# Moving the PE transposes of h from the shared `pt` bank into spare columns of the `pq` banks, with the PE waits around them rearranged

A Trainium2 kernel in raw Bass, reviewed for correctness before it was run.

## The reference

~~~python
import numpy as np
import jax
import jax.numpy as jnp
def _softmax(x, axis=-1):
    return jax.nn.softmax(x, axis=axis)
def _gelu(x):
    return jax.nn.gelu(x, approximate=True)
def _silu(x):
    return jax.nn.silu(x)
def _sigmoid(x):
    return jax.nn.sigmoid(x)
def _layernorm(x, axis=-1, eps=1e-05):
    m = jnp.mean(x, axis=axis, keepdims=True)
    v = jnp.var(x, axis=axis, keepdims=True)
    return (x - m) / jnp.sqrt(v + eps)
def _scatter_add(tgt, idx, src, axis=0):
    return tgt.at[idx].add(src)
def _segment_sum(src, seg, n):
    return jax.ops.segment_sum(src, seg, n)
kernel_name = 'mk_dlrm_tower_d1_rec_r8_ab68e7'
def setup_inputs(seed: int=0):
    np.random.seed(seed)
    _w = jnp.asarray
    def _rec_inputs():
        import jax
        import jax.numpy as jnp
        _tk = jax.random.key(seed)
        dense_ctx = jax.random.normal(jax.random.fold_in(_tk, 190), (2048, 16), jnp.float32)
        ids = jnp.stack([jax.random.randint(jax.random.fold_in(_tk, 200 + f), (2048,), 0, v, jnp.int32) for f, v in enumerate([1000, 125000, 12500, 125000, 12500, 12500, 1000, 12500, 1250, 125000, 1000, 125000, 1250, 1000, 125000, 1250, 12500, 1000, 125000, 1250, 12500, 125000, 12500, 125000, 1000, 1000, 1250, 125000, 1000, 12500, 125000, 125000, 125000, 125000, 12500, 12500, 12500, 12500, 1250])], axis=1)
        tbl_0 = 0.05 * jax.random.normal(jax.random.fold_in(_tk, 500 + 0), (1000, 16), jnp.float32)
        tbl_1 = 0.05 * jax.random.normal(jax.random.fold_in(_tk, 500 + 1), (125000, 16), jnp.float32)
        tbl_2 = 0.05 * jax.random.normal(jax.random.fold_in(_tk, 500 + 2), (12500, 16), jnp.float32)
        tbl_3 = 0.05 * jax.random.normal(jax.random.fold_in(_tk, 500 + 3), (125000, 16), jnp.float32)
        tbl_4 = 0.05 * jax.random.normal(jax.random.fold_in(_tk, 500 + 4), (12500, 16), jnp.float32)
        tbl_5 = 0.05 * jax.random.normal(jax.random.fold_in(_tk, 500 + 5), (12500, 16), jnp.float32)
        tbl_6 = 0.05 * jax.random.normal(jax.random.fold_in(_tk, 500 + 6), (1000, 16), jnp.float32)
        tbl_7 = 0.05 * jax.random.normal(jax.random.fold_in(_tk, 500 + 7), (12500, 16), jnp.float32)
        tbl_8 = 0.05 * jax.random.normal(jax.random.fold_in(_tk, 500 + 8), (1250, 16), jnp.float32)
        tbl_9 = 0.05 * jax.random.normal(jax.random.fold_in(_tk, 500 + 9), (125000, 16), jnp.float32)
        tbl_10 = 0.05 * jax.random.normal(jax.random.fold_in(_tk, 500 + 10), (1000, 16), jnp.float32)
        tbl_11 = 0.05 * jax.random.normal(jax.random.fold_in(_tk, 500 + 11), (125000, 16), jnp.float32)
        tbl_12 = 0.05 * jax.random.normal(jax.random.fold_in(_tk, 500 + 12), (1250, 16), jnp.float32)
        tbl_13 = 0.05 * jax.random.normal(jax.random.fold_in(_tk, 500 + 13), (1000, 16), jnp.float32)
        tbl_14 = 0.05 * jax.random.normal(jax.random.fold_in(_tk, 500 + 14), (125000, 16), jnp.float32)
        tbl_15 = 0.05 * jax.random.normal(jax.random.fold_in(_tk, 500 + 15), (1250, 16), jnp.float32)
        tbl_16 = 0.05 * jax.random.normal(jax.random.fold_in(_tk, 500 + 16), (12500, 16), jnp.float32)
        tbl_17 = 0.05 * jax.random.normal(jax.random.fold_in(_tk, 500 + 17), (1000, 16), jnp.float32)
        tbl_18 = 0.05 * jax.random.normal(jax.random.fold_in(_tk, 500 + 18), (125000, 16), jnp.float32)
        tbl_19 = 0.05 * jax.random.normal(jax.random.fold_in(_tk, 500 + 19), (1250, 16), jnp.float32)
        tbl_20 = 0.05 * jax.random.normal(jax.random.fold_in(_tk, 500 + 20), (12500, 16), jnp.float32)
        tbl_21 = 0.05 * jax.random.normal(jax.random.fold_in(_tk, 500 + 21), (125000, 16), jnp.float32)
        tbl_22 = 0.05 * jax.random.normal(jax.random.fold_in(_tk, 500 + 22), (12500, 16), jnp.float32)
        tbl_23 = 0.05 * jax.random.normal(jax.random.fold_in(_tk, 500 + 23), (125000, 16), jnp.float32)
        tbl_24 = 0.05 * jax.random.normal(jax.random.fold_in(_tk, 500 + 24), (1000, 16), jnp.float32)
        tbl_25 = 0.05 * jax.random.normal(jax.random.fold_in(_tk, 500 + 25), (1000, 16), jnp.float32)
        tbl_26 = 0.05 * jax.random.normal(jax.random.fold_in(_tk, 500 + 26), (1250, 16), jnp.float32)
        tbl_27 = 0.05 * jax.random.normal(jax.random.fold_in(_tk, 500 + 27), (125000, 16), jnp.float32)
        tbl_28 = 0.05 * jax.random.normal(jax.random.fold_in(_tk, 500 + 28), (1000, 16), jnp.float32)
        tbl_29 = 0.05 * jax.random.normal(jax.random.fold_in(_tk, 500 + 29), (12500, 16), jnp.float32)
        tbl_30 = 0.05 * jax.random.normal(jax.random.fold_in(_tk, 500 + 30), (125000, 16), jnp.float32)
        tbl_31 = 0.05 * jax.random.normal(jax.random.fold_in(_tk, 500 + 31), (125000, 16), jnp.float32)
        tbl_32 = 0.05 * jax.random.normal(jax.random.fold_in(_tk, 500 + 32), (125000, 16), jnp.float32)
        tbl_33 = 0.05 * jax.random.normal(jax.random.fold_in(_tk, 500 + 33), (125000, 16), jnp.float32)
        tbl_34 = 0.05 * jax.random.normal(jax.random.fold_in(_tk, 500 + 34), (12500, 16), jnp.float32)
        tbl_35 = 0.05 * jax.random.normal(jax.random.fold_in(_tk, 500 + 35), (12500, 16), jnp.float32)
        tbl_36 = 0.05 * jax.random.normal(jax.random.fold_in(_tk, 500 + 36), (12500, 16), jnp.float32)
        tbl_37 = 0.05 * jax.random.normal(jax.random.fold_in(_tk, 500 + 37), (12500, 16), jnp.float32)
        tbl_38 = 0.05 * jax.random.normal(jax.random.fold_in(_tk, 500 + 38), (1250, 16), jnp.float32)
        _rk = jax.random.fold_in(_tk, 7)
        W_top1 = 0.0606339 * jax.random.normal(jax.random.fold_in(_tk, 801), (272, 512), jnp.float32)
        W_top2 = 0.0441942 * jax.random.normal(jax.random.fold_in(_tk, 802), (512, 256), jnp.float32)
        W_top3 = 0.0625 * jax.random.normal(jax.random.fold_in(_tk, 803), (256, 1), jnp.float32)
        b_top1 = jnp.zeros((512,), jnp.float32)
        b_top2 = jnp.zeros((256,), jnp.float32)
        return (dense_ctx, ids, tbl_0, tbl_1, tbl_2, tbl_3, tbl_4, tbl_5, tbl_6, tbl_7, tbl_8, tbl_9, tbl_10, tbl_11, tbl_12, tbl_13, tbl_14, tbl_15, tbl_16, tbl_17, tbl_18, tbl_19, tbl_20, tbl_21, tbl_22, tbl_23, tbl_24, tbl_25, tbl_26, tbl_27, tbl_28, tbl_29, tbl_30, tbl_31, tbl_32, tbl_33, tbl_34, tbl_35, tbl_36, tbl_37, tbl_38, W_top1, b_top1, W_top2, b_top2, W_top3)
    dense_ctx, ids, tbl_0, tbl_1, tbl_2, tbl_3, tbl_4, tbl_5, tbl_6, tbl_7, tbl_8, tbl_9, tbl_10, tbl_11, tbl_12, tbl_13, tbl_14, tbl_15, tbl_16, tbl_17, tbl_18, tbl_19, tbl_20, tbl_21, tbl_22, tbl_23, tbl_24, tbl_25, tbl_26, tbl_27, tbl_28, tbl_29, tbl_30, tbl_31, tbl_32, tbl_33, tbl_34, tbl_35, tbl_36, tbl_37, tbl_38, W_top1, b_top1, W_top2, b_top2, W_top3 = _rec_inputs()
    def _L0_rec_setup():
        import jax, jax.numpy as jnp
        import numpy as np
        B, F0, D = (256, 39, 16)
        H1, H2 = (128, 128)
        key = jax.random.key(seed)
        k1, k2, k3 = jax.random.split(key, 3)
        x = jax.random.normal(k1, (B, F0, D), dtype=jnp.float32)
        def xavier(k, out_c, in_c):
            bound = np.sqrt(6.0 / (in_c + out_c)).astype(np.float32)
            return jax.random.uniform(k, (out_c, in_c, 1), dtype=jnp.float32, minval=-bound, maxval=bound)
        W0 = xavier(k2, H1, F0 * F0)
        W1 = xavier(k3, H2, F0 * H1)
        return {'input': x, 'W0': W0, 'W1': W1}
    _L0_rec_all = _L0_rec_setup()
    _L0_rec_in = {k: v for k, v in _L0_rec_all.items() if k in ('W0', 'W1')}
    del _L0_rec_all
    return {'dense_ctx': dense_ctx, 'ids': ids, 'tbl_0': tbl_0, 'tbl_1': tbl_1, 'tbl_2': tbl_2, 'tbl_3': tbl_3, 'tbl_4': tbl_4, 'tbl_5': tbl_5, 'tbl_6': tbl_6, 'tbl_7': tbl_7, 'tbl_8': tbl_8, 'tbl_9': tbl_9, 'tbl_10': tbl_10, 'tbl_11': tbl_11, 'tbl_12': tbl_12, 'tbl_13': tbl_13, 'tbl_14': tbl_14, 'tbl_15': tbl_15, 'tbl_16': tbl_16, 'tbl_17': tbl_17, 'tbl_18': tbl_18, 'tbl_19': tbl_19, 'tbl_20': tbl_20, 'tbl_21': tbl_21, 'tbl_22': tbl_22, 'tbl_23': tbl_23, 'tbl_24': tbl_24, 'tbl_25': tbl_25, 'tbl_26': tbl_26, 'tbl_27': tbl_27, 'tbl_28': tbl_28, 'tbl_29': tbl_29, 'tbl_30': tbl_30, 'tbl_31': tbl_31, 'tbl_32': tbl_32, 'tbl_33': tbl_33, 'tbl_34': tbl_34, 'tbl_35': tbl_35, 'tbl_36': tbl_36, 'tbl_37': tbl_37, 'tbl_38': tbl_38, 'W_top1': W_top1, 'b_top1': b_top1, 'W_top2': W_top2, 'b_top2': b_top2, 'W_top3': W_top3, 'L0_rec_W0': _L0_rec_in['W0'], 'L0_rec_W1': _L0_rec_in['W1']}
def reference(dense_ctx, ids, tbl_0, tbl_1, tbl_2, tbl_3, tbl_4, tbl_5, tbl_6, tbl_7, tbl_8, tbl_9, tbl_10, tbl_11, tbl_12, tbl_13, tbl_14, tbl_15, tbl_16, tbl_17, tbl_18, tbl_19, tbl_20, tbl_21, tbl_22, tbl_23, tbl_24, tbl_25, tbl_26, tbl_27, tbl_28, tbl_29, tbl_30, tbl_31, tbl_32, tbl_33, tbl_34, tbl_35, tbl_36, tbl_37, tbl_38, W_top1, b_top1, W_top2, b_top2, W_top3, L0_rec_W0, L0_rec_W1):
    import jax
    import jax.numpy as jnp
    def _L0_rec_ref(input, W0, W1):
        import jax, jax.numpy as jnp
        import numpy as np
        B, F0, D = (256, 39, 16)
        H1, H2 = (128, 128)
        x0 = input
        h = input
        outs = []
        for W in (W0, W1):
            Hout, P, _ = W.shape
            Hk = h.shape[1]
            Wr = W[:, :, 0].reshape(Hout, x0.shape[1], Hk)
            h = jnp.einsum('bfd,bqd,hfq->bhd', x0, h, Wr)
            outs.append(h)
        result = jnp.concatenate(outs, axis=1)
        return jnp.sum(result, axis=2)
    e = jnp.stack([tbl_0[ids[:, 0]], tbl_1[ids[:, 1]], tbl_2[ids[:, 2]], tbl_3[ids[:, 3]], tbl_4[ids[:, 4]], tbl_5[ids[:, 5]], tbl_6[ids[:, 6]], tbl_7[ids[:, 7]], tbl_8[ids[:, 8]], tbl_9[ids[:, 9]], tbl_10[ids[:, 10]], tbl_11[ids[:, 11]], tbl_12[ids[:, 12]], tbl_13[ids[:, 13]], tbl_14[ids[:, 14]], tbl_15[ids[:, 15]], tbl_16[ids[:, 16]], tbl_17[ids[:, 17]], tbl_18[ids[:, 18]], tbl_19[ids[:, 19]], tbl_20[ids[:, 20]], tbl_21[ids[:, 21]], tbl_22[ids[:, 22]], tbl_23[ids[:, 23]], tbl_24[ids[:, 24]], tbl_25[ids[:, 25]], tbl_26[ids[:, 26]], tbl_27[ids[:, 27]], tbl_28[ids[:, 28]], tbl_29[ids[:, 29]], tbl_30[ids[:, 30]], tbl_31[ids[:, 31]], tbl_32[ids[:, 32]], tbl_33[ids[:, 33]], tbl_34[ids[:, 34]], tbl_35[ids[:, 35]], tbl_36[ids[:, 36]], tbl_37[ids[:, 37]], tbl_38[ids[:, 38]]], axis=1)
    z = _L0_rec_ref(e, L0_rec_W0, L0_rec_W1)
    z = z.reshape(z.shape[0], -1)
    h = jnp.concatenate([z, dense_ctx], axis=1)
    h = jnp.maximum(h @ W_top1 + b_top1, 0.0)
    h = jnp.maximum(h @ W_top2 + b_top2, 0.0)
    y = h @ W_top3
    return y
_drawn_inputs = setup_inputs
def setup_inputs(seed=0):
    import zlib
    import numpy as np
    out = dict(_drawn_inputs(seed))
    spreads = {'b_top1': (0.0, 0.1), 'b_top2': (0.0, 0.1)}
    factors = {'tbl_0': 6.636,
     'tbl_1': 6.228,
     'tbl_2': 6.754,
     'tbl_3': 6.776,
     'tbl_4': 6.91,
     'tbl_5': 7.015,
     'tbl_6': 6.94,
     'tbl_7': 6.977,
     'tbl_8': 7.103,
     'tbl_9': 6.764,
     'tbl_10': 6.862,
     'tbl_11': 6.521,
     'tbl_12': 7.128,
     'tbl_13': 6.965,
     'tbl_14': 6.949,
     'tbl_15': 7.218,
     'tbl_16': 6.395,
     'tbl_17': 7.507,
     'tbl_18': 6.739,
     'tbl_19': 7.306,
     'tbl_20': 6.742,
     'tbl_21': 7.336,
     'tbl_22': 7.208,
     'tbl_23': 7.008,
     'tbl_24': 6.304,
     'tbl_25': 6.853,
     'tbl_26': 6.538,
     'tbl_27': 7.089,
     'tbl_28': 6.824,
     'tbl_29': 6.888,
     'tbl_30': 6.721,
     'tbl_31': 6.556,
     'tbl_32': 6.72,
     'tbl_33': 6.695,
     'tbl_34': 7.028,
     'tbl_35': 6.741,
     'tbl_36': 7.251,
     'tbl_37': 6.433,
     'tbl_38': 7.03,
     'L0_rec_W1': 8.0}
    for name, (base, spread) in spreads.items():
        noise = np.random.default_rng([zlib.crc32(name.encode()), seed]).standard_normal(out[name].shape)
        drawn = base * np.exp(spread * noise) if base else spread * noise
        out[name] = jnp.asarray(drawn.astype(out[name].dtype))
    for name, factor in factors.items():
        out[name] = (out[name] * factor).astype(out[name].dtype)
    return out
~~~

## The kernel before

This version passed the check below.

~~~python
import concourse.bass as bass
from concourse import mybir
from contextlib import ExitStack
B, F, D = 2048, 39, 16
H = 128
P = 128
F1 = F + 1
PARTS = 3
SH = 3
R = SH * F
NSHIFT = (F + 1) // 2
J = -(-NSHIFT // SH)
TILES = B // P
NB = 512
BPT = P * D // NB
CHUNKS = TILES * BPT
BB = NB // D
C4 = NB // P
QR = 4
QP = P // QR
QB = QP // D
LOADS = ((0, 1), (11, 2), (0, 3), (17, 3), (16, 0))
NL = len(LOADS)
GROUPS = (((0, 2), (0, 3)), ((0, 1), (0, 4)), ((1, 2), (1, 3)), ((1, 4),))
PAIR_OPS = len(GROUPS)
USES = tuple(max(e for e in range(PAIR_OPS) if any(n in ab for ab in GROUPS[e])) + 1 for n in range(NL))
SROWS = F + max(max(b, b + q * (SH - 1)) for b, q in LOADS)
SPLIT = (0, 1, 2, 4, 5, 6)
FULL = (3,)
SPLIT_OP = (0, 0, 1, 1, 2, 2)
FULL_OP = (3,)
NS, NF = len(SPLIT), len(FULL)
ROUNDS = ((0, 2), (2, 4), (4, 6))
NH = len(ROUNDS)
ROUND_OF = (0, 0, 1, 1, 2, 2)
M1, M2 = 4, 2
DK = D + 1
KS = 2 * 32 + DK
SMALL = 1000
NO = 8
NG = F - NO
NR = 8
NA = SMALL // NR
OG = 4
BATCH = (0, 10, 20, 26, NG)
NE = len(BATCH) - 1
STORE_AFTER = ((), (0,), (1,), (2, 3))
STORE_LATE = ((), (), (0,), (1, 2, 3))
STORE_EARLY = ((), (0, 1), (2, 3), ())
WR = 16 * (1 + NE + sum(f < SROWS - F for f in BATCH))
def build(nc, ids, ids_small, ids_small_t, tables, small, w0a, w0b, w1t, wt1, wt2, wt3, b2, dstack, consts, out):
    f32, f32r, bf16, i32 = mybir.dt.float32, mybir.dt.float32r, mybir.dt.bfloat16, mybir.dt.int32
    ALU, ACT, AX = mybir.AluOpType, mybir.ActivationFunctionType, mybir.AxisListType
    with ExitStack() as ctx:
        def sb(name, shape, dt=f32):
            return ctx.enter_context(nc.sbuf_tensor(name, shape, dt))
        def pb(name, shape, dt=f32):
            return ctx.enter_context(nc.psum_tensor(name, shape, dt))
        def sem(name):
            return ctx.enter_context(nc.semaphore(name))
        scratch = nc.dram_tensor("shifted", (2, SROWS, P * D), f32).ap()
        fieldwise = nc.dram_tensor("fieldwise", (2, P, D * F), f32).ap()
        blocks = nc.dram_tensor("blocks", (TILES, NO * P), bf16).ap()
        idx = sb("idx", [P, TILES, NG], i32)
        rows = sb("rows", [P, 2, F, D])
        turned = sb("turned", [P, D, F])
        sh = sb("sh", [R, 2, NL, NB])
        pairs = sb("pairs", [R, 2, NF, NB])
        raws = sb("raws", [R, NS, NB])
        pairs_hi = sb("pairs_hi", [R, 2, NS, NB], f32r)
        pairs_lo = sb("pairs_lo", [R, 2, NS, NB], f32r)
        h_sb = sb("h_sb", [H, NB])
        hT = sb("hT", [P, C4, H])
        xd = sb("xd", [P, 2, D, QB, F1])
        g_sb = sb("g_sb", [H, F1, P])
        w0 = sb("w0", [R, NF, H])
        w0_hi = sb("w0_hi", [R, NS, H], f32r)
        w0_lo = sb("w0_lo", [R, NS, H], f32r)
        tabs = sb("tabs", [NA, NO, PARTS, P], bf16)
        blk = sb("blk", [NA, NO * P], bf16)
        oneh = sb("oneh", [NA, NO * P], bf16)
        sel = sb("sel", [P, OG, NR, D])
        inblk = sb("inblk", [P, TILES, NO, NR], bf16)
        w1 = sb("w1", [H, F, H])
        wt1_sb = sb("wt1_sb", [P, 2, M1 * P])
        ds = sb("ds", [KS, B], f32r)
        wds = sb("wds", [KS, M1 * P], f32r)
        wt2_sb = sb("wt2_sb", [P, M1, M2 * P])
        wt3_sb = sb("wt3_sb", [P, M2])
        b2_sb = sb("b2_sb", [P, M2])
        z = sb("z", [H, 2, P])
        u1 = sb("u1", [P, M1, P])
        u2 = sb("u2", [P, M2, P])
        y = sb("y", [1, 2, P])
        OI, OM, OA = 0, P, P + QB
        OR = OA + 1
        cst = sb("cst", [P, OR + NR])
        ident = cst[:, OI:OI + P]
        own = cst[:, OM:OM + QB]
        w0x = sh[:, 0, :, :].rearrange("r a b -> r (a b)")[:, 0:2 * J * H].rearrange("r (u j h) -> r u j h", u=2, j=J)
        w0s = sh[:, 1, 0:2, :].rearrange("r a b -> r (a b)")[:, 0:NS * H].rearrange("r (j h) -> r j h", j=NS)
        small_t = raws[0:TILES, 0:2, :].rearrange("t a b -> t (a b)").bitcast(i32)
        block_t = raws[0:TILES, 2:4, :].rearrange("t a b -> t (a b)").bitcast(i32)
        small_ids = g_sb[:, 36, :].bitcast(i32)
        in_ids = g_sb[:, 37, :].bitcast(i32)
        in_f = g_sb[:, 38, :]
        traw = g_sb[0:NA, 20:28, :]
        tres = g_sb[0:NA, 28:36, :]
        raw = g_sb[0:KS, 0:(B + M1 * P) // P, :].rearrange("k a b -> k (a b)")
        pc = pb("pc", [P, NB])
        pt = pb("pt", [P, NB])
        ph = pb("ph", [H, 2, NB])
        pq = pb("pq", [P, 4, NB])
        first = (pq[:, 1, :], pq[:, 3, :])
        TURN = J * BPT
        s_ids = [sem("s_ids0"), sem("s_ids1")]
        s_gather = [[sem(f"s_gather{p}_{e}") for e in range(NE)] for p in range(2)]
        s_const, s_w0, s_w1, s_mlpw = sem("s_const"), sem("s_w0"), sem("s_w1"), sem("s_mlpw")
        s_dense = sem("s_dense")
        s_setup = sem("s_setup")
        s_turned, s_field = sem("s_turned"), sem("s_field")
        s_wr = sem("s_wr")
        s_sh = [[sem(f"s_sh{b}_{n}") for n in range(NL)] for b in range(2)]
        s_pairs, s_main = sem("s_pairs"), sem("s_main")
        s_hi, s_lo = sem("s_hi"), sem("s_lo")
        s_h, s_hTp, s_hT = sem("s_h"), sem("s_hTp"), sem("s_hT")
        s_xd = [sem("s_xd0"), sem("s_xd1")]
        s_g, s_ga = sem("s_g"), sem("s_ga")
        s_z2, s_z1c, s_z2c = sem("s_z2"), sem("s_z1c"), sem("s_z2c")
        s_mlp, s_act = sem("s_mlp"), sem("s_act")
        s_out = [sem("s_out0"), sem("s_out1")]
        s_small, s_tab, s_blocks, s_blk = sem("s_small"), sem("s_tab"), sem("s_blocks"), sem("s_blk")
        s_oneh, s_cand, s_sel, s_off = sem("s_oneh"), sem("s_cand"), sem("s_sel"), sem("s_off")
        block = ctx.enter_context(nc.Block())
        @block.sync
        def _(sp):
            def load_blocks(t):
                if t:
                    sp.wait_ge(s_oneh, t)
                src = bass.AP(blocks.tensor, t * NO * P, [[0, NA], [1, NO * P]])
                sp.dma_start(blk[:, :], src).then_inc(s_blk, 16)
            def store(t, r0, f0, n):
                dst = scratch[t % 2, r0:r0 + n, :].rearrange("f (b d) -> b f d", d=D)
                sp.dma_start(dst, rows[:, t % 2, f0:f0 + n, :]).then_inc(s_wr, 16)
            def store_gathered(t, e):
                f0, n = BATCH[e], BATCH[e + 1] - BATCH[e]
                sp.wait_ge(s_gather[t % 2][e], 16 * n * (t // 2 + 1))
                store(t, f0, f0, n)
                if f0 < SROWS - F:
                    store(t, F + f0, f0, min(n, SROWS - F - f0))
            def store_picked(t):
                sp.wait_ge(s_off, 2 * t + 2)
                store(t, NG, NG, NO)
            def load_shifted(k, n):
                if k >= CHUNKS:
                    return
                t, c = k // BPT, k % BPT
                if c == 0 and n == 0:
                    sp.wait_ge(s_wr, WR * (t + 1))
                if k >= 2:
                    sp.wait_ge(s_pairs, PAIR_OPS * (k - 2) + USES[n])
                b, q = LOADS[n]
                src = bass.AP(scratch.tensor, (t % 2 * SROWS + b) * P * D + c * NB, [[P * D, F], [q * P * D, SH], [1, NB]])
                sp.dma_start(sh[:, k % 2, n, :], src).then_inc(s_sh[k % 2][n], 16)
            def store_fields(t):
                sp.wait_ge(s_turned, t + 1)
                sp.dma_start(fieldwise[t % 2, :, :], turned.rearrange("b d f -> b (d f)")).then_inc(s_field, 16)
            def load_fields(t):
                sp.wait_ge(s_field, 16 * t + 16)
                if t >= 2:
                    sp.wait_ge(s_g, BPT * (t - 1))
                for r in range(QR):
                    for b in range(QB):
                        p0 = r * QP + b * D
                        src = bass.AP(fieldwise.tensor, (t % 2 * P * D + p0) * F, [[F, D], [P * F, D], [1, F]])
                        sp.dma_start(xd[p0:p0 + D, t % 2, :, b, 0:F], src).then_inc(s_xd[t % 2], 16)
            sp.dma_start(idx[:, 0, :], ids[:, 0, :]).then_inc(s_ids[0], 16)
            sp.dma_start(small_t, ids_small_t[:, :]).then_inc(s_small, 16)
            sp.dma_start(small_ids, ids_small[:, :]).then_inc(s_small, 16)
            sp.dma_start(cst[:, :], consts[:, :]).then_inc(s_const, 16)
            for o in range(NO):
                sp.dma_start(traw[:, o, :], small[o].rearrange("(a r) d -> a (r d)", r=NR)).then_inc(s_tab, 16)
            sp.wait_ge(s_setup, 2)
            sp.dma_start(blocks[:, :], oneh[0:TILES, :]).then_inc(s_blocks, 16)
            sp.dma_start(idx[:, 1:TILES, :], ids[:, 1:TILES, :]).then_inc(s_ids[1], 16)
            sp.wait_ge(s_blocks, 16)
            load_blocks(0)
            sp.dma_start(w0x[:, 0, :, :], w0a[:, :, :]).then_inc(s_w0, 16)
            sp.dma_start(w0x[:, 1, :, :], w0b[:, :, :]).then_inc(s_w0, 16)
            sp.dma_start(raw, dstack[:, :]).then_inc(s_dense, 16)
            load_blocks(1)
            load_blocks(2)
            store_picked(0)
            for e in range(NE):
                store_gathered(0, e)
            sp.wait_ge(s_setup, 16)
            load_shifted(0, 0)
            for t in range(TILES):
                for c in range(BPT):
                    k = BPT * t + c
                    for n in (2, 3, 1, 4):
                        load_shifted(k, n)
                    if c == BPT - 1 and t + 3 < TILES:
                        load_blocks(t + 3)
                    if t + 1 < TILES:
                        for e in (STORE_EARLY if t >= 2 else STORE_LATE if t else STORE_AFTER)[c]:
                            store_gathered(t + 1, e)
                        if c == (BPT - 2 if t >= 2 else BPT - 1):
                            store_picked(t + 1)
                    load_shifted(k + 1, 0)
                    if c == 1:
                        store_fields(t)
                    if c == 2:
                        load_fields(t)
        @block.gpsimd
        def _(pool):
            for t in range(TILES):
                p = t % 2
                if t < 2:
                    pool.wait_ge(s_ids[t], 16)
                else:
                    pool.wait_ge(s_turned, t - 1)
                    pool.wait_ge(s_wr, WR * (t - 1))
                for f in range(NG):
                    product = TURN * (t - 2) - TURN // 2 + TURN * f // NG
                    if product > 0:
                        pool.wait_ge(s_main, product)
                    done = s_gather[p][max(e for e in range(NE) if BATCH[e] <= f)]
                    pool.indirect_dma_start(rows[:, p, f, :], None, tables[f][:, :],
                                            bass.IndirectOffsetOnAxis(ap=idx[:, t, f:f + 1], axis=0)
                                            ).then_inc(done, 16)
        @block.tensor
        def _(pe):
            def candidates(t, half, q):
                pe.wait_ge(s_oneh, t + 1)
                for o in range(OG):
                    n = OG * half + o
                    for a in range(PARTS):
                        last = nc.tensor.matmul(q[:, o * P:(o + 1) * P], oneh[:, n * P:(n + 1) * P], tabs[:, n, a, :],
                                                start=a == 0, stop=a == PARTS - 1)
                last.then_inc(s_cand, 1)
            def transpose_h(k):
                pe.wait_ge(s_h, k + 1)
                for g in range(C4):
                    last = nc.tensor.transpose(pt[:, g * P:(g + 1) * P], h_sb[:, g * P:(g + 1) * P], ident)
                last.then_inc(s_hTp, 1)
            def contract(k):
                t, c = k // BPT, k % BPT
                pe.wait_ge(s_hT, k + 1)
                if c == 0:
                    pe.wait_ge(s_xd[t % 2], 16 * QR * QB * (t // 2 + 1))
                for g in range(C4):
                    for r in range(QR):
                        s = slice(r * QP, (r + 1) * QP)
                        o = pq[:, r, 0:C4 * QB * F1].rearrange("q (f g b) -> q g b f", g=C4, b=QB)[:, g, :, :]
                        last = nc.tensor.matmul(o, hT[s, g, :], xd[s, t % 2, c * C4 + g, :, :], start=True, stop=True)
                last.then_inc(s_g, 1)
            def main(k, j):
                start, stop, o = j == 0, j == J - 1, ph[:, k % 2, :]
                if j in SPLIT:
                    n = SPLIT.index(j)
                    pe.wait_ge(s_lo, NH * k + ROUND_OF[n] + 1)
                    hi, lo = pairs_hi[:, k % 2, n, :], pairs_lo[:, k % 2, n, :]
                    nc.tensor.matmul(o, w0_hi[:, n, :], hi, start=start, stop=False)
                    nc.tensor.matmul(o, w0_lo[:, n, :], hi, start=False, stop=False)
                    last = nc.tensor.matmul(o, w0_hi[:, n, :], lo, start=False, stop=stop)
                else:
                    n = FULL.index(j)
                    pe.wait_ge(s_pairs, PAIR_OPS * k + FULL_OP[n] + 1)
                    last = nc.tensor.matmul(o, w0[:, n, :], pairs[:, k % 2, n, :], start=start, stop=stop)
                last.then_inc(s_main, 1)
            def cin2(t):
                pe.wait_ge(s_ga, BPT * (t + 1))
                for f in range(F):
                    last = nc.tensor.matmul(pt[:, 0:P], w1[:, f, :], g_sb[:, f, :], start=f == 0, stop=f == F - 1)
                last.then_inc(s_z2, 1)
            def mlp(t, part):
                if part == 0:
                    pe.wait_ge(s_z1c, t + 1)
                    pe.wait_ge(s_z2c, t + 1)
                    for m in range(M1):
                        o, w = pt[:, m * P:(m + 1) * P], slice(m * P, (m + 1) * P)
                        nc.tensor.matmul(o, wt1_sb[:, 0, w], z[:, 0, :], start=True, stop=False)
                        nc.tensor.matmul(o, wds[:, w], ds[:, t * P:(t + 1) * P], start=False, stop=False)
                        last = nc.tensor.matmul(o, wt1_sb[:, 1, w], z[:, 1, :], start=False, stop=True)
                elif part == 1:
                    pe.wait_ge(s_act, 3 * t + 1)
                    for e in range(M2):
                        for a in range(M1):
                            last = nc.tensor.matmul(pt[:, e * P:(e + 1) * P], wt2_sb[:, a, e * P:(e + 1) * P],
                                                    u1[:, a, :], start=a == 0, stop=a == M1 - 1)
                else:
                    pe.wait_ge(s_act, 3 * t + 2)
                    for a in range(M2):
                        last = nc.tensor.matmul(pt[0:1, 0:P], wt3_sb[:, a:a + 1], u2[:, a, :],
                                                start=a == 0, stop=a == M2 - 1)
                last.then_inc(s_mlp, 1)
            def top_read(k):
                t, cc = k // BPT, k % BPT
                if cc == 0 and t >= 2:
                    pe.wait_ge(s_act, 3 * (t - 2) + 3)
                if cc == 1 and t:
                    pe.wait_ge(s_z2c, t)
                if cc >= 2 and t:
                    pe.wait_ge(s_act, 3 * (t - 1) + cc - 1)
            def slot(k):
                t, cc = k // BPT, k % BPT
                if k >= 2:
                    pe.wait_ge(s_h, k - 1)
                main(k, 0)
                main(k, 1)
                main(k, 2)
                if k:
                    top_read(k - 1)
                    transpose_h(k - 1)
                if cc == 1 and t + 2 < TILES:
                    candidates(t + 2, 0, pc)
                if cc == 2 and t + 2 < TILES:
                    pe.wait_ge(s_sel, 2 * (t + 2) + 1)
                    candidates(t + 2, 1, pc)
                main(k, 3)
                main(k, 4)
                main(k, 5)
                main(k, 6)
                if k:
                    pe.wait_ge(s_hT, k)
                if cc == 0 and t >= 2:
                    mlp(t - 2, 2)
                if cc == 1 and t:
                    cin2(t - 1)
                if cc >= 2 and t:
                    mlp(t - 1, cc - 2)
                if k:
                    if k >= 2:
                        pe.wait_ge(s_ga, k - 1)
                    contract(k - 1)
            pe.wait_ge(s_setup, 9)
            for t in range(2):
                for half in range(2):
                    if t:
                        pe.wait_ge(s_sel, half + 1)
                    candidates(t, half, first[half])
            pe.wait_ge(s_sel, 4)
            pe.wait_ge(s_setup, 20)
            for k in range(CHUNKS):
                if k == BPT:
                    pe.wait_ge(s_w1, 16)
                    pe.wait_ge(s_mlpw, 16 * 4)
                slot(k)
            k, t = CHUNKS - 1, TILES - 1
            top_read(k)
            transpose_h(k)
            pe.wait_ge(s_ga, k)
            contract(k)
            mlp(t - 1, 2)
            pe.wait_ge(s_act, 3 * t)
            cin2(t)
            for part in range(3):
                mlp(t, part)
        @block.scalar
        def _(act):
            def copy(o, i):
                return nc.scalar.activation(o, i, ACT.Copy)
            def turn(t):
                for e in range(NE):
                    act.wait_ge(s_gather[t % 2][e], 16 * (BATCH[e + 1] - BATCH[e]) * (t // 2 + 1))
                if t:
                    act.wait_ge(s_field, 16 * t)
                act.wait_ge(s_off, 2 * t + 2)
                copy(turned[:, :, :], rows[:, t % 2, :, :].rearrange("b f d -> b d f")).then_inc(s_turned, 1)
            def high(k, e):
                if k >= CHUNKS:
                    return
                n0, n1 = ROUNDS[e]
                act.wait_ge(s_pairs, PAIR_OPS * k + SPLIT_OP[n0] + 1)
                if k >= 2:
                    act.wait_ge(s_main, J * (k - 2) + SPLIT[n1 - 1] + 1)
                copy(pairs_hi[:, k % 2, n0:n1, :], raws[:, n0:n1, :]).then_inc(s_hi, 1)
            def copy_h(k):
                act.wait_ge(s_main, J * k + J)
                if k:
                    act.wait_ge(s_hTp, k)
                copy(h_sb[:, :], ph[:, k % 2, :]).then_inc(s_h, 1)
            def copy_hT(k):
                act.wait_ge(s_hTp, k + 1)
                if k:
                    act.wait_ge(s_g, k)
                copy(hT[:, :, :], pt.rearrange("p (g q) -> p g q", g=C4)).then_inc(s_hT, 1)
            def copy_g(k):
                t, c = k // BPT, k % BPT
                act.wait_ge(s_g, k + 1)
                if c == 0 and t:
                    act.wait_ge(s_z1c, t)
                    act.wait_ge(s_z2, t)
                copy(g_sb[:, :, c * BB:(c + 1) * BB].rearrange("q f (r x) -> q r f x", r=QR),
                     pq[:, :, 0:C4 * QB * F1].rearrange("q r (f x) -> q r f x", f=F1)).then_inc(s_ga, 1)
            def copy_z1(t):
                act.wait_ge(s_ga, BPT * (t + 1))
                copy(z[:, 0, :], g_sb[:, F, :]).then_inc(s_z1c, 1)
            def copy_z2(t):
                act.wait_ge(s_z2, t + 1)
                copy(z[:, 1, :], pt[:, 0:P]).then_inc(s_z2c, 1)
            def mlp_out(t, part):
                act.wait_ge(s_mlp, 3 * t + part + 1)
                if part == 0:
                    last = nc.scalar.activation(u1.rearrange("p m b -> p (m b)"), pt[:, :], ACT.Relu)
                elif part == 1:
                    for e in range(M2):
                        last = nc.scalar.activation(u2[:, e, :], pt[:, e * P:(e + 1) * P], ACT.Relu,
                                                    bias=b2_sb[:, e:e + 1])
                else:
                    if t >= 2:
                        act.wait_ge(s_out[t % 2], 16 * (t // 2))
                    last = copy(y[:, t % 2, :], pt[0:1, 0:P])
                last.then_inc(s_act, 1)
                if part == 2:
                    act.wait_ge(s_act, 3 * t + 3)
                    act.dma_start(out[t * P:(t + 1) * P, :].rearrange("b a -> a b"), y[:, t % 2, :]).then_inc(s_out[t % 2], 16)
            def top_out(k):
                t, cc = k // BPT, k % BPT
                if cc == 0 and t >= 2:
                    mlp_out(t - 2, 2)
                if cc == 1 and t:
                    copy_z2(t - 1)
                if cc >= 2 and t:
                    mlp_out(t - 1, cc - 2)
            def slot(k):
                t, cc = k // BPT, k % BPT
                if k:
                    copy_h(k - 1)
                if cc == 2:
                    high(k + 1, 0)
                if k:
                    top_out(k - 1)
                if k >= 2:
                    copy_g(k - 2)
                if cc == 1 and t:
                    copy_z1(t - 1)
                if k == BPT - 1:
                    copy_hT(k - 1)
                if cc != 2:
                    high(k + 1, 0)
                if k and k != BPT - 1:
                    copy_hT(k - 1)
                if cc == 1 and t and t + 1 < TILES:
                    turn(t + 1)
                high(k + 1, 1)
                high(k + 1, 2)
                if k == BPT - 1:
                    turn(1)
            act.wait_ge(s_dense, 16)
            act.dma_start(w1[:, :, :], w1t[:, :, :]).then_inc(s_w1, 16)
            act.dma_start(wt1_sb[:, :, :], wt1[:, :, :]).then_inc(s_mlpw, 16)
            act.dma_start(wt2_sb[:, :, :], wt2[:, :, :]).then_inc(s_mlpw, 16)
            act.dma_start(wt3_sb[:, :], wt3[:, :]).then_inc(s_mlpw, 16)
            act.dma_start(b2_sb[:, :], b2[:, :]).then_inc(s_mlpw, 16)
            turn(0)
            high(0, 0)
            high(0, 1)
            high(0, 2)
            for k in range(CHUNKS):
                if k == 1:
                    act.wait_ge(s_setup, 20)
                if k == BPT:
                    act.wait_ge(s_mlpw, 16 * 4)
                slot(k)
            k, t = CHUNKS - 1, TILES - 1
            copy_h(k)
            top_out(k)
            copy_g(k - 1)
            copy_hT(k)
            mlp_out(t - 1, 2)
            copy_g(k)
            copy_z1(t)
            copy_z2(t)
            for part in range(3):
                mlp_out(t, part)
            for b in range(2):
                act.wait_ge(s_out[b], 16 * TILES // 2)
        @block.vector
        def _(dve):
            def one_hot(t):
                dve.wait_ge(s_blk, 16 * t + 16)
                if t:
                    dve.wait_ge(s_cand, 2 * t)
                nc.vector.tensor_scalar(oneh[:, :], blk[:, :], cst[0:NA, OA:OA + 1], None, ALU.is_equal
                                        ).then_inc(s_oneh, 1)
            def masked(t, half, q):
                dve.wait_ge(s_cand, 2 * t + half + 1)
                if t or half:
                    dve.wait_ge(s_off, 2 * t + half)
                mask = inblk[:, t, OG * half:OG * half + OG, :]
                nc.vector.tensor_tensor(sel[:, :, :, :], q[:, :].rearrange("p (f r d) -> p f r d", f=OG, r=NR),
                                        mask.unsqueeze(3).to_broadcast([P, OG, NR, D]), ALU.mult).then_inc(s_sel, 1)
            def picked(t, half):
                dve.wait_ge(s_sel, 2 * t + half + 1)
                if t >= 2:
                    dve.wait_ge(s_wr, WR * (t - 1))
                    dve.wait_ge(s_turned, t - 1)
                f0 = NG + OG * half
                nc.vector.tensor_reduce(rows[:, t % 2, f0:f0 + OG, :], sel.rearrange("p f r d -> p f d r"),
                                        AX.X, ALU.add).then_inc(s_off, 1)
            def pair(k, e):
                v, loads = GROUPS[e][0][0], [b for _, b in GROUPS[e]]
                for n in [v] + loads:
                    dve.wait_ge(s_sh[k % 2][n], 16 * (k // 2) + 16)
                if e in SPLIT_OP:
                    n0 = SPLIT_OP.index(e)
                    o = raws[:, n0:n0 + len(loads), :]
                    if k:
                        dve.wait_ge(s_lo, NH * (k - 1) + ROUND_OF[n0] + 1)
                else:
                    n0 = FULL_OP.index(e)
                    o = pairs[:, k % 2, n0:n0 + len(loads), :]
                    if k >= 2:
                        dve.wait_ge(s_main, J * (k - 2) + FULL[n0 + len(loads) - 1] + 1)
                x = sh[:, k % 2, v, :].unsqueeze(1).to_broadcast([R, len(loads), NB])
                step = loads[-1] - loads[0] if len(loads) > 1 else 1
                nc.vector.tensor_tensor(o, x, sh[:, k % 2, loads[0]:loads[-1] + 1:step, :], ALU.mult).then_inc(s_pairs, 1)
            def low(k, e):
                n0, n1 = ROUNDS[e]
                dve.wait_ge(s_hi, NH * k + e + 1)
                if k >= 2:
                    dve.wait_ge(s_main, J * (k - 2) + SPLIT[n1 - 1] + 1)
                nc.vector.tensor_tensor(pairs_lo[:, k % 2, n0:n1, :], raws[:, n0:n1, :],
                                        pairs_hi[:, k % 2, n0:n1, :].bitcast(f32), ALU.subtract).then_inc(s_lo, 1)
            def chunk(k):
                t, cc = k // BPT, k % BPT
                late = k == BPT
                pair(k, 0)
                if k and not late:
                    low(k - 1, 1)
                pair(k, 1)
                if k and not late:
                    low(k - 1, 2)
                if cc == 2 and t + 2 < TILES:
                    masked(t + 2, 0, pc)
                    picked(t + 2, 0)
                pair(k, 2)
                low(k, 0)
                if cc == 3 and t + 2 < TILES:
                    masked(t + 2, 1, pc)
                    picked(t + 2, 1)
                pair(k, 3)
                if cc == 1 and t + 2 < TILES:
                    one_hot(t + 2)
                if k == BPT - 1:
                    low(k, 1)
                    low(k, 2)
            dve.wait_ge(s_const, 16)
            dve.wait_ge(s_small, 32)
            nc.vector.tensor_scalar(block_t, small_t, NR.bit_length() - 1, None, ALU.arith_shift_right).then_inc(s_setup, 1)
            dve.wait_ge(s_setup, 1)
            nc.vector.tensor_copy(oneh[0:TILES, :], block_t).then_inc(s_setup, 1)
            nc.vector.tensor_scalar(in_ids, small_ids, NR - 1, None, ALU.bitwise_and).then_inc(s_setup, 1)
            dve.wait_ge(s_setup, 3)
            nc.vector.tensor_copy(in_f, in_ids).then_inc(s_setup, 1)
            dve.wait_ge(s_setup, 4)
            nc.vector.tensor_tensor(inblk.rearrange("p t f r -> p (t f) r"), in_f.unsqueeze(2).to_broadcast([P, P, NR]),
                                    cst[:, OR:OR + NR].unsqueeze(1).to_broadcast([P, P, NR]), ALU.is_equal).then_inc(s_setup, 1)
            dve.wait_ge(s_tab, 16 * NO)
            nc.vector.tensor_copy(tabs[:, :, 0, :], traw).then_inc(s_setup, 1)
            dve.wait_ge(s_setup, 6)
            nc.vector.tensor_tensor(tres, traw, tabs[:, :, 0, :], ALU.subtract).then_inc(s_setup, 1)
            dve.wait_ge(s_setup, 7)
            nc.vector.tensor_copy(tabs[:, :, 1, :], tres).then_inc(s_setup, 1)
            dve.wait_ge(s_setup, 8)
            nc.vector.tensor_tensor(tabs[:, :, 2, :], tres, tabs[:, :, 1, :], ALU.subtract).then_inc(s_setup, 1)
            one_hot(0)
            nc.vector.memset(xd[:, :, :, :, :], 0.0).then_inc(s_setup, 1)
            dve.wait_ge(s_setup, 10)
            for p in range(2):
                nc.vector.tensor_copy(xd[:, p, :, :, F], own.unsqueeze(1).to_broadcast([P, D, QB])).then_inc(s_setup, 1)
            for half in range(2):
                masked(0, half, first[half])
                picked(0, half)
            one_hot(1)
            dve.wait_ge(s_w0, 32)
            nc.vector.tensor_tensor(w0s, w0x[:, 0, 0:NS, :], w0x[:, 1, 0:NS, :], ALU.add).then_inc(s_setup, 1)
            nc.vector.tensor_tensor(w0[:, :, :], w0x[:, 0, NS:J, :], w0x[:, 1, NS:J, :], ALU.add).then_inc(s_setup, 1)
            dve.wait_ge(s_setup, 14)
            nc.vector.tensor_copy(w0_hi[:, :, :], w0s).then_inc(s_setup, 1)
            dve.wait_ge(s_setup, 15)
            nc.vector.tensor_tensor(w0_lo[:, :, :], w0s, w0_hi[:, :, :].bitcast(f32), ALU.subtract).then_inc(s_setup, 1)
            for half in range(2):
                masked(1, half, first[half])
                picked(1, half)
            dve.wait_ge(s_dense, 16)
            nc.vector.tensor_copy(ds[:, :], raw[:, 0:B]).then_inc(s_setup, 1)
            nc.vector.tensor_copy(wds[:, :], raw[:, B:]).then_inc(s_setup, 1)
            dve.wait_ge(s_setup, 18)
            nc.vector.tensor_tensor(ds[64:KS, :], raw[64:KS, 0:B], ds[64:KS, :].bitcast(f32), ALU.subtract
                                    ).then_inc(s_setup, 1)
            nc.vector.tensor_tensor(wds[32:32 + DK, :], raw[32:32 + DK, B:], wds[32:32 + DK, :].bitcast(f32), ALU.subtract
                                    ).then_inc(s_setup, 1)
            for k in range(CHUNKS):
                chunk(k)
            k = CHUNKS - 1
            low(k, 1)
            low(k, 2)
def constants():
    import numpy as np
    steps = np.zeros((P, 1 + NR), np.float32)
    steps[:, 0] = np.arange(P)
    steps[:, 1:] = np.arange(NR)
    own = np.zeros((P, QB), np.float32)
    own[np.arange(P), (np.arange(P) % QP) // D] = 1.0
    return np.ascontiguousarray(np.concatenate([np.eye(P, dtype=np.float32), own, steps], axis=1))
def kernel(**inputs):
    import numpy as np
    import concourse.bacc as bacc
    from concourse.bass_utils import run_bass_kernel_spmd
    x = {n: np.asarray(a) for n, a in inputs.items()}
    small = [f for f in range(F) if x[f"tbl_{f}"].shape[0] == SMALL]
    order = [f for f in range(F) if f not in small] + small
    w0 = x["L0_rec_W0"][:, :, 0].reshape(H, F, F)[:, order][:, :, order]
    w0a = np.zeros((F, SH, J, H), np.float32)
    w0b = np.zeros((F, SH, J, H), np.float32)
    fs = np.arange(F)
    seen = np.zeros((F, F), bool)
    ops = [p for e in SPLIT_OP + FULL_OP for p in GROUPS[e]]
    products = list(dict.fromkeys(ops))
    for j, (u, v) in enumerate(products):
        for s in range(SH):
            f, q = (fs + LOADS[u][0] + LOADS[u][1] * s) % F, (fs + LOADS[v][0] + LOADS[v][1] * s) % F
            if seen[f[0], q[0]]:
                continue
            seen[f, q] = seen[q, f] = True
            w0a[:, s, j, :] = w0[:, f, q].T
            if f[0] != q[0]:
                w0b[:, s, j, :] = w0[:, q, f].T
    ids = x["ids"].reshape(TILES, BPT, QR, C4, QB, F).transpose(0, 1, 3, 2, 4, 5).reshape(TILES, P, F)[:, :, order]
    dense = np.zeros((KS, B + M1 * P), np.float32)
    for o in range(0, KS, 32):
        dense[o:o + D, 0:B] = x["dense_ctx"].T
        dense[o + D, 0:B] = 1.0
        dense[o:o + D, B:] = x["W_top1"][2 * H:]
        dense[o + D, B:] = x["b_top1"]
    arrays = {
        "ids": np.ascontiguousarray(ids[:, :, 0:NG].transpose(1, 0, 2)),
        "ids_small": np.ascontiguousarray(ids[:, :, NG:].transpose(1, 0, 2).reshape(P, TILES * NO)),
        "ids_small_t": np.ascontiguousarray(ids[:, :, NG:].transpose(0, 2, 1).reshape(TILES, NO * P)),
        **{f"tbl_{f}": np.ascontiguousarray(x[f"tbl_{f}"]) for f in range(F)},
        "w0a": w0a.reshape(R, J, H), "w0b": w0b.reshape(R, J, H),
        "w1t": np.ascontiguousarray(x["L0_rec_W1"][:, :, 0].reshape(H, F, H)[:, order].transpose(2, 1, 0)),
        "wt1": np.ascontiguousarray(x["W_top1"][0:2 * H].reshape(2, P, M1 * P).transpose(1, 0, 2)),
        "wt2": np.ascontiguousarray(x["W_top2"].reshape(M1, P, M2 * P).transpose(1, 0, 2)),
        "wt3": np.ascontiguousarray(x["W_top3"].reshape(M2, P).T),
        "b2": np.ascontiguousarray(x["b_top2"].reshape(M2, P).T),
        "dstack": dense,
        "consts": constants(),
    }
    nc = bacc.Bacc("TRN2", target_bir_lowering=False, num_devices=1)
    ap = {n: nc.dram_tensor(n, a.shape, mybir.dt.from_np(a.dtype), kind="ExternalInput").ap() for n, a in arrays.items()}
    out = nc.dram_tensor("out", (B, 1), mybir.dt.float32, kind="ExternalOutput").ap()
    build(nc, ap["ids"], ap["ids_small"], ap["ids_small_t"], [ap[f"tbl_{f}"] for f in order[0:NG]],
          [ap[f"tbl_{f}"] for f in small], ap["w0a"], ap["w0b"], ap["w1t"], ap["wt1"],
          ap["wt2"], ap["wt3"], ap["b2"], ap["dstack"], ap["consts"], out)
    result = run_bass_kernel_spmd(nc, [arrays], core_ids=[0])
    return result.results[0]["out"]
~~~

## The change

The change takes the four 128×128 transposes of each chunk's h out of `pt`, which they shared with the second-layer contraction and the MLP. It places them in columns 320 to 447 of the four `pq` banks, beside the 320 columns that `contract` fills. `transpose_h` then no longer waits for the top tower to release `pt`, and the top tower no longer waits for `copy_hT`. `top_read` moves down to just before the `pt` writers, and the old `s_hT` wait is left to `contract`.

~~~diff
--- before.py
+++ after.py
@@ -111,8 +111,9 @@
         pt = pb("pt", [P, NB])
         ph = pb("ph", [H, 2, NB])
         pq = pb("pq", [P, 4, NB])
         first = (pq[:, 1, :], pq[:, 3, :])
+        TC = C4 * QB * F1
         TURN = J * BPT
         s_ids = [sem("s_ids0"), sem("s_ids1")]
         s_gather = [[sem(f"s_gather{p}_{e}") for e in range(NE)] for p in range(2)]
         s_const, s_w0, s_w1, s_mlpw = sem("s_const"), sem("s_w0"), sem("s_w1"), sem("s_mlpw")
@@ -241,9 +242,9 @@
                 last.then_inc(s_cand, 1)
             def transpose_h(k):
                 pe.wait_ge(s_h, k + 1)
                 for g in range(C4):
-                    last = nc.tensor.transpose(pt[:, g * P:(g + 1) * P], h_sb[:, g * P:(g + 1) * P], ident)
+                    last = nc.tensor.transpose(pq[:, g, TC:TC + P], h_sb[:, g * P:(g + 1) * P], ident)
                 last.then_inc(s_hTp, 1)
             def contract(k):
                 t, c = k // BPT, k % BPT
                 pe.wait_ge(s_hT, k + 1)
@@ -310,9 +311,8 @@
                 main(k, 0)
                 main(k, 1)
                 main(k, 2)
                 if k:
-                    top_read(k - 1)
                     transpose_h(k - 1)
                 if cc == 1 and t + 2 < TILES:
                     candidates(t + 2, 0, pc)
                 if cc == 2 and t + 2 < TILES:
@@ -322,9 +322,9 @@
                 main(k, 4)
                 main(k, 5)
                 main(k, 6)
                 if k:
-                    pe.wait_ge(s_hT, k)
+                    top_read(k - 1)
                 if cc == 0 and t >= 2:
                     mlp(t - 2, 2)
                 if cc == 1 and t:
                     cin2(t - 1)
@@ -347,12 +347,12 @@
                     pe.wait_ge(s_w1, 16)
                     pe.wait_ge(s_mlpw, 16 * 4)
                 slot(k)
             k, t = CHUNKS - 1, TILES - 1
-            top_read(k)
             transpose_h(k)
             pe.wait_ge(s_ga, k)
             contract(k)
+            top_read(k)
             mlp(t - 1, 2)
             pe.wait_ge(s_act, 3 * t)
             cin2(t)
             for part in range(3):
@@ -384,9 +384,9 @@
             def copy_hT(k):
                 act.wait_ge(s_hTp, k + 1)
                 if k:
                     act.wait_ge(s_g, k)
-                copy(hT[:, :, :], pt.rearrange("p (g q) -> p g q", g=C4)).then_inc(s_hT, 1)
+                copy(hT[:, :, :], pq[:, :, TC:TC + P]).then_inc(s_hT, 1)
             def copy_g(k):
                 t, c = k // BPT, k % BPT
                 act.wait_ge(s_g, k + 1)
                 if c == 0 and t:
~~~

## The check

The check is the build for the chip, then a run in the instruction-level simulator with its race detector on. The run must end, and the outputs must be finite and agree with the reference within bounds. The ways it can end:

A. it passes
B. a data race: two accesses to the same memory (SBUF, PSUM or DRAM) that nothing orders, a PSUM bank conflict among them
C. a semaphore race: a wait that different increments can meet, or an increment or clear that is not ordered with a wait and can change what the wait sees
D. deadlock or hang: instructions wait on each other for ever, whether the build finds the cycle, the simulator stops, or the run times out
E. NaN or inf turns up in an output or on the way
F. wrong values: finite, but they differ from the reference by more than the check allows
G. a read of memory that was never written or still holds another tile's data, or an access out of bounds
H. the build refuses the kernel: no space, an operand or instruction that the hardware rules do not allow, or a check of the builder such as low-precision accumulation
I. the chip stops the program with an error

## The review, before the run

**Space and shapes.** `TC = C4 * QB * F1` is 4·2·40 = 320, and `TC + P` is 448, which fits in a 512-column bank. `contract` and `copy_g` use columns 0:320 and the transposes use 320:448, so the bytes are disjoint. `pq[:, :, TC:TC+P]` is [128, 4, 128], which matches `hT`. PSUM stays at 1+1+2+4 = 8 banks.

**Written-bits.** Each transpose and each `contract` matmul is a complete group (`start=True, stop=True`). No sum is open in `pq` when a transpose clears a bank's bits. The old `contract` already issued four starts into one bank, so cleared bits over finished data did no harm.

**`pt` after the move.** Its writers are `mlp` and `cin2`, and its readers are `copy_z2` and `mlp_out`.
- `top_read(k - 1)` now stands directly before the next writer in slot k.
- cc 0 waits for `s_act` 3(t-2)+3, cc 1 for `s_z2c` t, and cc 2 and 3 for `s_act` 3(t-1)+1 and +2. Each covers the `pt` read of the previous slot.
- In the tail, `top_read(63)` waits for `s_act` 44 before `mlp(14, 2)`, and the wait for 45 precedes `cin2(15)`. This is safe.

**`hT` and the transposed columns.**
- `copy_hT(k-1)` waits for `s_hTp` k and `s_g` k-1.
- `contract(k-1)` waits for `s_hT` k, so it cannot write `pq` during that read.
- `transpose_h(k-1)` follows `contract(k-2)` on PE, which waited for `s_hT` k-1, so the old transposed columns have been read.

**`h_sb`.** `copy_h` still waits for `s_hTp`.

**Setup use of `pq`.** `first` is banks 1 and 3, and `pe.wait_ge(s_sel, 4)` closes those DVE reads before slot 0.

**Deadlock and semaphores.** ACT slot k runs `copy_h(k-1)`, `top_out(k-1)`, `copy_g(k-2)` and `copy_hT(k-1)`. `top_out(k-1)` needs PE slot k-1, and `copy_g(k-2)` needs `contract(k-2)`. PE's later waits in slot k are met by these in turn. No cycle appears, and no semaphore gains a second incrementing engine.

**Least trusted place: `transpose_h(k-1)` against `copy_g(k-2)`.** Both now touch all four `pq` banks on all 128 partitions. PE writes columns 320:448 and ScalarE reads columns 0:320.
- PE enters the transposes after `pe.wait_ge(s_h, k + 1)`, which for argument k-1 means `s_h >= k`. That count comes from `copy_h(k-1)`.
- On ScalarE, `copy_g(k-2)` comes after `copy_h(k-1)`, so this wait says nothing about it.
- `copy_g(k-2)` waits only for `s_g >= k-1`, which PE raised at the end of slot k-1. It does not wait for the transposes.
- The only PE wait on that read is `pe.wait_ge(s_ga, k - 1)`, and it stands just before `contract(k-1)`, after the transposes.

With k = 2, `transpose_h(1)` needs `s_h >= 2`. `copy_g(0)` follows `copy_h(1)` and needs `s_g >= 1`. Neither waits for the other, and the pattern repeats up to `transpose_h(63)` against `copy_g(62)` in the tail.

The nine matmuls of `main(k,0..2)` may hide some of the read. That is timing and not order, and at cc 2 `high(k + 1, 0)` delays `copy_g` further.

The Trainium skill's page "PSUM — Partial Sum Buffer" says that two engines in one bank and quadrant at once collide even at disjoint columns. It says the guard must be per bank and quadrant, not per address. The old code kept to this, because the transposes went to `pt` and every `pt` reader was waited for first.

**Numerics.** The same fp32 transposes and copies are used, so values are unchanged if nothing collides. The remaining doubt is whether the detector judges PSUM by bank or only by byte. By byte, the change is clean.

Chances: A 0.21, B 0.71, C 0.01, D 0.02, E 0.01, F 0.01, G 0.01, H 0.01, I 0.01.

Forecast: B

## The result

The version failed with a data race.

~~~text
PsumBankConflict: PSUM bank conflict (core 0): PE WRITE(pq) and the earlier Activation READ(pq) both use PSUM bank 4, partitions 0-31, and nothing orders them: the earlier instruction is Activation instruction #20 and engine PE is only synchronized with Activation instructions through #18. Two engines may not access one 2048-byte PSUM bank within the same 32-partition quadrant at the same time, reads included and whether or not their bytes overlap (here partitions 0-127 on Activation and 0-127 on PE): the bank is one single-ported RAM per partition and the hardware does not arbitrate. On trn2 the NEFF runs to completion and NRT reports TRAINIUM_NC_ERROR_TYPE_PSUM_COLLISION (NRT_EXEC_COMPLETED_WITH_ERR, code 1004), a colliding read can return corrupted data and a colliding Activation or DVE write is mostly dropped; measured for every pairing of a PE write, an Activation read or write and a DVE read or write in one block, clean across quadrants and across banks. Order the two with a semaphore wait, or put them on different banks. (neuron-cc's scheduler fences such pairs, in a pass concourse does not run; Tile serializes the accesses to each PSUM bank.)
Prior Instruction I-7899 : ACT Activation wait:S[s_g]>=1 out=[dt.float32@g_sb_set:[[5120, 128], [8, 4], [128, 40], [1, 8]]] in=[dt.float32@pq_set:[[2048, 128], [512, 4], [1, 320]], 0, 1, 0] func=ActivationFunctionType.Copy  update:S[s_ga]++1
Current Instruction I-3245 :  PE Matmult wait:S[s_h]>=2 out=[dt.float32@pq_set+320:[[2048, 128], [1, 128]]] in=[dt.float32@cst_set:[[139, 128], [1, 128]], dt.float32@h_sb_set:[[512, 128], [1, 128]]] start_tensor_calc=True stop_tensor_calc=True is_transpose=True tile_size=(128, 128) tile_position=(0, 0) 
~~~

## The repair

A later version passed the same check. Against the failing version:

~~~diff
--- before.py
+++ after.py
@@ -112,7 +112,6 @@
         ph = pb("ph", [H, 2, NB])
         pq = pb("pq", [P, 4, NB])
         first = (pq[:, 1, :], pq[:, 3, :])
-        TC = C4 * QB * F1
         TURN = J * BPT
         s_ids = [sem("s_ids0"), sem("s_ids1")]
         s_gather = [[sem(f"s_gather{p}_{e}") for e in range(NE)] for p in range(2)]
@@ -243,7 +242,7 @@
             def transpose_h(k):
                 pe.wait_ge(s_h, k + 1)
                 for g in range(C4):
-                    last = nc.tensor.transpose(pq[:, g, TC:TC + P], h_sb[:, g * P:(g + 1) * P], ident)
+                    last = nc.tensor.transpose(pt[:, g * P:(g + 1) * P], h_sb[:, g * P:(g + 1) * P], ident)
                 last.then_inc(s_hTp, 1)
             def contract(k):
                 t, c = k // BPT, k % BPT
@@ -273,14 +272,14 @@
             def cin2(t):
                 pe.wait_ge(s_ga, BPT * (t + 1))
                 for f in range(F):
-                    last = nc.tensor.matmul(pt[:, 0:P], w1[:, f, :], g_sb[:, f, :], start=f == 0, stop=f == F - 1)
+                    last = nc.tensor.matmul(pc[:, 0:P], w1[:, f, :], g_sb[:, f, :], start=f == 0, stop=f == F - 1)
                 last.then_inc(s_z2, 1)
             def mlp(t, part):
                 if part == 0:
                     pe.wait_ge(s_z1c, t + 1)
                     pe.wait_ge(s_z2c, t + 1)
                     for m in range(M1):
-                        o, w = pt[:, m * P:(m + 1) * P], slice(m * P, (m + 1) * P)
+                        o, w = pc[:, m * P:(m + 1) * P], slice(m * P, (m + 1) * P)
                         nc.tensor.matmul(o, wt1_sb[:, 0, w], z[:, 0, :], start=True, stop=False)
                         nc.tensor.matmul(o, wds[:, w], ds[:, t * P:(t + 1) * P], start=False, stop=False)
                         last = nc.tensor.matmul(o, wt1_sb[:, 1, w], z[:, 1, :], start=False, stop=True)
@@ -288,12 +287,12 @@
                     pe.wait_ge(s_act, 3 * t + 1)
                     for e in range(M2):
                         for a in range(M1):
-                            last = nc.tensor.matmul(pt[:, e * P:(e + 1) * P], wt2_sb[:, a, e * P:(e + 1) * P],
+                            last = nc.tensor.matmul(pc[:, e * P:(e + 1) * P], wt2_sb[:, a, e * P:(e + 1) * P],
                                                     u1[:, a, :], start=a == 0, stop=a == M1 - 1)
                 else:
                     pe.wait_ge(s_act, 3 * t + 2)
                     for a in range(M2):
-                        last = nc.tensor.matmul(pt[0:1, 0:P], wt3_sb[:, a:a + 1], u2[:, a, :],
+                        last = nc.tensor.matmul(pc[0:1, 0:P], wt3_sb[:, a:a + 1], u2[:, a, :],
                                                 start=a == 0, stop=a == M2 - 1)
                 last.then_inc(s_mlp, 1)
             def top_read(k):
@@ -308,16 +307,17 @@
                 t, cc = k // BPT, k % BPT
                 if k >= 2:
                     pe.wait_ge(s_h, k - 1)
+                if cc in (2, 3) and t + 2 < TILES:
+                    pe.wait_ge(s_sel, 2 * (t + 2) + cc - 1)
                 main(k, 0)
                 main(k, 1)
                 main(k, 2)
                 if k:
                     transpose_h(k - 1)
                 if cc == 1 and t + 2 < TILES:
-                    candidates(t + 2, 0, pc)
+                    candidates(t + 2, 0, ph[:, (k + 1) % 2, :])
                 if cc == 2 and t + 2 < TILES:
-                    pe.wait_ge(s_sel, 2 * (t + 2) + 1)
-                    candidates(t + 2, 1, pc)
+                    candidates(t + 2, 1, ph[:, (k + 1) % 2, :])
                 main(k, 3)
                 main(k, 4)
                 main(k, 5)
@@ -385,7 +385,7 @@
                 act.wait_ge(s_hTp, k + 1)
                 if k:
                     act.wait_ge(s_g, k)
-                copy(hT[:, :, :], pq[:, :, TC:TC + P]).then_inc(s_hT, 1)
+                copy(hT[:, :, :], pt.rearrange("p (g q) -> p g q", g=C4)).then_inc(s_hT, 1)
             def copy_g(k):
                 t, c = k // BPT, k % BPT
                 act.wait_ge(s_g, k + 1)
@@ -399,19 +399,19 @@
                 copy(z[:, 0, :], g_sb[:, F, :]).then_inc(s_z1c, 1)
             def copy_z2(t):
                 act.wait_ge(s_z2, t + 1)
-                copy(z[:, 1, :], pt[:, 0:P]).then_inc(s_z2c, 1)
+                copy(z[:, 1, :], pc[:, 0:P]).then_inc(s_z2c, 1)
             def mlp_out(t, part):
                 act.wait_ge(s_mlp, 3 * t + part + 1)
                 if part == 0:
-                    last = nc.scalar.activation(u1.rearrange("p m b -> p (m b)"), pt[:, :], ACT.Relu)
+                    last = nc.scalar.activation(u1.rearrange("p m b -> p (m b)"), pc[:, :], ACT.Relu)
                 elif part == 1:
                     for e in range(M2):
-                        last = nc.scalar.activation(u2[:, e, :], pt[:, e * P:(e + 1) * P], ACT.Relu,
+                        last = nc.scalar.activation(u2[:, e, :], pc[:, e * P:(e + 1) * P], ACT.Relu,
                                                     bias=b2_sb[:, e:e + 1])
                 else:
                     if t >= 2:
                         act.wait_ge(s_out[t % 2], 16 * (t // 2))
-                    last = copy(y[:, t % 2, :], pt[0:1, 0:P])
+                    last = copy(y[:, t % 2, :], pc[0:1, 0:P])
                 last.then_inc(s_act, 1)
                 if part == 2:
                     act.wait_ge(s_act, 3 * t + 3)
@@ -534,12 +534,12 @@
                 if k and not late:
                     low(k - 1, 2)
                 if cc == 2 and t + 2 < TILES:
-                    masked(t + 2, 0, pc)
+                    masked(t + 2, 0, ph[:, 0, :])
                     picked(t + 2, 0)
                 pair(k, 2)
                 low(k, 0)
                 if cc == 3 and t + 2 < TILES:
-                    masked(t + 2, 1, pc)
+                    masked(t + 2, 1, ph[:, 1, :])
                     picked(t + 2, 1)
                 pair(k, 3)
                 if cc == 1 and t + 2 < TILES:
~~~

## Which parts matter

Each of these was run through the same check:

- only the part of the repair at lines 317 to 388 (from `candidates(t + 2, 0, pc)`) of the failing version: read memory that it had not written, or went out of bounds ("RuntimeError: Attempt to read data for psum tensor pt (id: 2) accessed memory that's uninitialized")
- the repair without its part at lines 115 to 246 (from `TC = C4 * QB * F1`) of the failing version: read memory that it had not written, or went out of bounds ("RuntimeError: Attempt to read data for psum tensor pt (id: 2) accessed memory that's uninitialized")
- the repair without its part at lines 276 to 283 (from `last = nc.tensor.matmul(pt[:, 0:P], w1[:, f, :], g_sb[:, f, :], start=`) of the failing version: read memory that it had not written, or went out of bounds ("RuntimeError: Attempt to read data for psum tensor pc (id: 1) accessed memory that's uninitialized")
- the repair without its part at lines 291 to 311 (from `last = nc.tensor.matmul(pt[:, e * P:(e + 1) * P], wt2_sb[:, a, e * P:(`) of the failing version: failed with a data race ("PsumBankConflict: PSUM bank conflict (core 0): PE WRITE(ph) and the earlier DVE READ(ph) both use PSUM bank 3, partitions 0-31, and nothing orders them: the earlier instruction is DVE instruction #59 and engine PE is only synchronized with DVE instructions through #58. Two engines may not access one 2048-byte PSUM bank within the same 32-partition quadrant at the same time, reads included and whether or not their bytes overlap (here partitions 0-127 on DVE and 0-127 on PE): the bank is one single-ported RAM per partition and the hardware does not arbitra")
- the repair without its part at lines 402 to 409 (from `copy(z[:, 1, :], pt[:, 0:P]).then_inc(s_z2c, 1)`) of the failing version: failed with a data race ("PsumBankConflict: PSUM bank conflict (core 0): PE WRITE(pt) and the earlier Activation READ(pt) both use PSUM bank 1, partitions 0-31, and nothing orders them: the earlier instruction is Activation instruction #47 and engine PE is only synchronized with Activation instructions through #45. Two engines may not access one 2048-byte PSUM bank within the same 32-partition quadrant at the same time, reads included and whether or not their bytes overlap (here partitions 0-127 on Activation and 0-127 on PE): the bank is one single-ported RAM per partition and t")
- the repair without its part at lines 414 to 542 (from `last = copy(y[:, t % 2, :], pt[0:1, 0:P])`) of the failing version: read memory that it had not written, or went out of bounds ("RuntimeError: Attempt to read data for psum tensor pc (id: 1) accessed memory that's uninitialized")

## Why

**The fault.** `transpose_h` now writes `pq[:, g, TC:TC + P]`, and `copy_g` reads `pq[:, :, 0:C4 * QB * F1]`. The columns are 320:448 and 0:320, so no byte is shared. The four banks and all 128 partitions are.

In PE slot k the order is `main(k, 0..2)`, `transpose_h(k - 1)`, the remaining mains, `top_read` and its `pt` writers, `pe.wait_ge(s_ga, k - 1)`, `contract(k - 1)`. The waits that cover `copy_g(k-2)` come after the transposes. The wait inside `transpose_h` is for `s_h >= k`, raised by `copy_h(k-1)`. In ScalarE slot k, `copy_g(k-2)` stands after `copy_h(k-1)` and does not wait for the transposes. Neither side orders the other.

**The message.** PE waits `S[s_h]>=2` and writes `pq_set+320`: this is `transpose_h(1)` with g = 0. ScalarE waits `S[s_g]>=1`: this is `copy_g(0)`. Banks in declaration order are `pc` 0, `pt` 1, `ph` 2–3 and `pq` 4–7, so bank 4 is `pq[:, 0, :]`.

The instruction numbers agree if waits are not counted:
- five DMA starts, `turn(0)` and three `high` make 9;
- slot 0 has three `high`, making 12;
- slot 1 has `copy_h(0)`, three `high` and `copy_hT(0)`, making 17.

Then `copy_h(1)` is #18, `high(3, 0)` is #19 and `copy_g(0)` is #20. PE was synchronized through #18.

**What removes it.** The transposes return to `pt` (the part from line 115), and `copy_hT` reads `pt` again. `pq` then has `contract` as its only PE writer inside the loop, and that still waits for `s_ga`.

This alone would leave the transposes into `pt` unordered with the top tower's reads of it, because `top_read` stays after the transposes. The run without the part at lines 402 to 409 shows such a conflict. With `copy_z2` and two `mlp_out` reads left on `pt`, the check reported a PE write of `pt` against Activation #47, with PE synchronized through #45. By the same count `copy_h(5)` is #45 and `copy_z2(0)` is #47.

So `cin2`, `mlp` and their readers move to `pc`, and the former `pc` user, `candidates`, moves to the other `ph` bank. `transpose_h(k-1)` has already waited for `copy_h(k-1)`, so that bank has been read.

The new `s_sel` wait at the top of `slot` guards the next `main` against `masked`. Without its part (lines 291 to 311) the check reported PE WRITE(ph) against DVE READ(ph) in bank 3.

This is a cure. Each bank has a PE writer that waits for its last reader.

**What the other runs show.** The remaining part runs ended in uninitialised reads of `pt` or `pc`. Each had split a move, so that writer and reader named different banks. They show that the halves belong together, not that this layout is the only one. Deleting `TC` is tidying.

The version before the change also passed, with the transposes in `pt` and `top_read` ahead of them. A smaller repair that keeps the new layout would put the `s_ga` wait before `transpose_h`, in `slot` and in the tail (not run).

**Not settled.** The check stopped at the first pair. By reading, the same pair recurs every slot through `transpose_h(63)` and `copy_g(62)`. No run shows how far the two overlap in time.

## On a chip

Yes, whenever the two overlap: the Trainium skill's page "PSUM — Partial Sum Buffer" reports that a TensorE write and a ScalarE read of one bank and quadrant raise PSUM_COLLISION even at disjoint columns. The run then ends with status 1004, and the colliding read mostly returns wrong data, which here would go into `g_sb`. Whether the timing overlaps on silicon is not shown.

## The review in hindsight

The review forecast B and named the exact pair, down to `transpose_h(1)` against `copy_g(0)`. The deciding step was to ask which ScalarE instruction the PE wait stands for: "That count comes from `copy_h(k-1)`", and `copy_g(k-2)` "comes after `copy_h(k-1)`, so this wait says nothing about it". It then found a covering wait, `s_ga`, below the transposes, and refused to take the nine intervening matmuls as order. Disjoint columns were not accepted as safety, because the guard was taken per bank and quadrant.

Two sentences are loose. "`copy_g(k-2)` waits only for `s_g >= k-1`" leaves out the `s_z1c` and `s_z2` waits in `copy_g` when c is 0 and t is not. Neither depends on the transposes of that slot. "The only PE wait on that read" passes over two others: at cc 1 `cin2(t - 1)` waits for the same `s_ga` count, and the `s_hT` wait in `contract(k-1)` stands for `copy_hT(k-1)`, which follows `copy_g(k-2)` on ScalarE. Both also come after the transposes, so the conclusion stands.

The doubt whether the detector judges by byte was the main reason for the 0.21 on A. The tool message closes it: "whether or not their bytes overlap".

## What to carry to other kernels

When a write moves into spare columns of a PSUM bank, list every access by other engines to that bank within the same 32-partition quadrants, reads and writes, and find the wait that orders each one with the new write; disjoint columns do not help. For a semaphore raised several times by one in-order engine, identify the instruction that raises the awaited count: anything later on that engine is not covered by that wait. When a wait is moved down past an access, check which bank that access uses, because putting the access back into the old bank later without the wait can bring in a race there.
